# Order of the sync engine's input loads: projection, router and normalisation weights issued among the patch loads

A Trainium2 kernel in raw Bass, reviewed for correctness before it was run.

## The reference

~~~python
import numpy as np
import jax
import jax.numpy as jnp
def _softmax(x, axis=-1):
    return jax.nn.softmax(x, axis=axis)
def _gelu(x):
    return jax.nn.gelu(x, approximate=True)
def _silu(x):
    return jax.nn.silu(x)
def _sigmoid(x):
    return jax.nn.sigmoid(x)
def _layernorm(x, axis=-1, eps=1e-05):
    m = jnp.mean(x, axis=axis, keepdims=True)
    v = jnp.var(x, axis=axis, keepdims=True)
    return (x - m) / jnp.sqrt(v + eps)
def _scatter_add(tgt, idx, src, axis=0):
    return tgt.at[idx].add(src)
def _segment_sum(src, seg, n):
    return jax.ops.segment_sum(src, seg, n)
kernel_name = 'mk_early_fusion_d1_tok_img1024_r4_b84700'
def setup_inputs(seed: int=0):
    np.random.seed(seed)
    _w = jnp.asarray
    def _rec_inputs():
        import jax
        import jax.numpy as jnp
        _rk = jax.random.key(seed)
        x = -0.00016672 + 0.999947 * jax.random.normal(jax.random.fold_in(_rk, 1), (32, 3, 96, 96), jnp.float32)
        txt = -1.44135e-05 + 0.554504 * jax.random.normal(jax.random.fold_in(_rk, 2), (32, 32, 256), jnp.float32)
        return (x, txt)
    x, txt = _rec_inputs()
    def _L0_tok_setup():
        import jax, jax.numpy as jnp
        import numpy as np
        P = 16
        def _patchify(x):
            B, C, H, W = x.shape
            gh, gw = (H // P, W // P)
            x = x.reshape(B, C, gh, P, gw, P)
            x = x.transpose(0, 2, 4, 1, 3, 5)
            return x.reshape(B, gh * gw, C * P * P)
        key = jax.random.key(seed)
        k1, k2, k3, k4, k5 = jax.random.split(key, 5)
        B, C, S = (64, 3, 96)
        lin_in, lout = (P * P * C, 256)
        n_patches = (S // P) ** 2
        return {'x': jax.random.normal(k1, (B, C, S, S), dtype=jnp.float32), 'W': jax.random.normal(k2, (lout, lin_in), dtype=jnp.float32) * 0.02, 'b': jax.random.normal(k3, (lout,), dtype=jnp.float32) * 0.02, 'class_token': jax.random.normal(k4, (1, 1, lout), dtype=jnp.float32) * 0.02, 'pos_embedding': jax.random.normal(k5, (1, n_patches + 1, lout), dtype=jnp.float32) * 0.02}
    _L0_tok_all = _L0_tok_setup()
    _L0_tok_in = {k: v for k, v in _L0_tok_all.items() if k in ('W', 'b', 'class_token', 'pos_embedding')}
    del _L0_tok_all
    def _L0_attn_setup():
        import jax, jax.numpy as jnp
        import numpy as np
        B, T, C = (2, 512, 256)
        LAT = 64
        N_HEAD = 16
        HEAD_DIM = C // N_HEAD
        SCALE = 1.0 / np.sqrt(HEAD_DIM).astype(np.float32)
        key = jax.random.key(seed)
        ks = jax.random.split(key, 9)
        s_in = 0.02
        return {'x': jax.random.normal(ks[0], (B, T, C), dtype=jnp.float32), 'wq_lat': jax.random.normal(ks[1], (C, LAT), dtype=jnp.float32) * s_in, 'wk_lat': jax.random.normal(ks[2], (C, LAT), dtype=jnp.float32) * s_in, 'wv_lat': jax.random.normal(ks[3], (C, LAT), dtype=jnp.float32) * s_in, 'wq_heads': jax.random.normal(ks[4], (LAT, C), dtype=jnp.float32) * s_in, 'wk_heads': jax.random.normal(ks[5], (LAT, C), dtype=jnp.float32) * s_in, 'wv_heads': jax.random.normal(ks[6], (LAT, C), dtype=jnp.float32) * s_in, 'w_proj': jax.random.normal(ks[7], (C, C), dtype=jnp.float32) * s_in, 'b_proj': jnp.zeros((C,), dtype=jnp.float32)}
    _L0_attn_all = _L0_attn_setup()
    _L0_attn_in = {k: v for k, v in _L0_attn_all.items() if k in ('wq_lat', 'wk_lat', 'wv_lat', 'wq_heads', 'wk_heads', 'wv_heads', 'w_proj', 'b_proj')}
    del _L0_attn_all
    def _L0_ffn_setup():
        import jax, jax.numpy as jnp
        import numpy as np
        B, S, D, H, E = (64, 256, 256, 64, 8)
        EPS = 1e-05
        key = jax.random.key(seed)
        ks = jax.random.split(key, 8)
        x = jax.random.normal(ks[0], (B, S, D), jnp.float32)
        return {'x': x, 'ln_g': jnp.ones((D,), jnp.float32), 'ln_b': jnp.zeros((D,), jnp.float32), 'bn_g': jnp.ones((D,), jnp.float32), 'bn_b': jnp.zeros((D,), jnp.float32), 'bn_mean': jax.random.normal(ks[1], (D,), jnp.float32) * 0.01, 'bn_var': jnp.ones((D,), jnp.float32), 'Wr': jax.random.normal(ks[2], (D, E), jnp.float32) * 0.02, 'br': jnp.zeros((E,), jnp.float32), 'W_down': jax.random.normal(ks[3], (E, D, H), jnp.float32) * 0.02, 'b_down': jnp.zeros((E, H), jnp.float32), 'W_up': jax.random.normal(ks[4], (E, H, D), jnp.float32) * 0.02, 'b_up': jnp.zeros((E, D), jnp.float32)}
    _L0_ffn_all = _L0_ffn_setup()
    _L0_ffn_in = {k: v for k, v in _L0_ffn_all.items() if k in ('ln_g', 'ln_b', 'bn_g', 'bn_b', 'bn_mean', 'bn_var', 'Wr', 'br', 'W_down', 'b_down', 'W_up', 'b_up')}
    del _L0_ffn_all
    return {'x': x, 'txt': txt, 'L0_tok_W': _L0_tok_in['W'], 'L0_tok_b': _L0_tok_in['b'], 'L0_tok_class_token': _L0_tok_in['class_token'], 'L0_tok_pos_embedding': _L0_tok_in['pos_embedding'], 'L0_attn_wq_lat': _L0_attn_in['wq_lat'], 'L0_attn_wk_lat': _L0_attn_in['wk_lat'], 'L0_attn_wv_lat': _L0_attn_in['wv_lat'], 'L0_attn_wq_heads': _L0_attn_in['wq_heads'], 'L0_attn_wk_heads': _L0_attn_in['wk_heads'], 'L0_attn_wv_heads': _L0_attn_in['wv_heads'], 'L0_attn_w_proj': _L0_attn_in['w_proj'], 'L0_attn_b_proj': _L0_attn_in['b_proj'], 'L0_ffn_ln_g': _L0_ffn_in['ln_g'], 'L0_ffn_ln_b': _L0_ffn_in['ln_b'], 'L0_ffn_bn_g': _L0_ffn_in['bn_g'], 'L0_ffn_bn_b': _L0_ffn_in['bn_b'], 'L0_ffn_bn_mean': _L0_ffn_in['bn_mean'], 'L0_ffn_bn_var': _L0_ffn_in['bn_var'], 'L0_ffn_Wr': _L0_ffn_in['Wr'], 'L0_ffn_br': _L0_ffn_in['br'], 'L0_ffn_W_down': _L0_ffn_in['W_down'], 'L0_ffn_b_down': _L0_ffn_in['b_down'], 'L0_ffn_W_up': _L0_ffn_in['W_up'], 'L0_ffn_b_up': _L0_ffn_in['b_up']}
def reference(x, txt, L0_tok_W, L0_tok_b, L0_tok_class_token, L0_tok_pos_embedding, L0_attn_wq_lat, L0_attn_wk_lat, L0_attn_wv_lat, L0_attn_wq_heads, L0_attn_wk_heads, L0_attn_wv_heads, L0_attn_w_proj, L0_attn_b_proj, L0_ffn_ln_g, L0_ffn_ln_b, L0_ffn_bn_g, L0_ffn_bn_b, L0_ffn_bn_mean, L0_ffn_bn_var, L0_ffn_Wr, L0_ffn_br, L0_ffn_W_down, L0_ffn_b_down, L0_ffn_W_up, L0_ffn_b_up):
    import jax
    import jax.numpy as jnp
    def _L0_tok_ref(x, W, b, class_token, pos_embedding):
        import jax, jax.numpy as jnp
        import numpy as np
        P = 16
        def _patchify(x):
            B, C, H, W = x.shape
            gh, gw = (H // P, W // P)
            x = x.reshape(B, C, gh, P, gw, P)
            x = x.transpose(0, 2, 4, 1, 3, 5)
            return x.reshape(B, gh * gw, C * P * P)
        patches = _patchify(x)
        proj = jnp.einsum('bnk,dk->bnd', patches, W) + b
        B = x.shape[0]
        cls = jnp.broadcast_to(class_token, (B, 1, proj.shape[-1]))
        out = jnp.concatenate([cls, proj], axis=1) + pos_embedding
        return out
    def _L0_attn_ref(x, wq_lat, wk_lat, wv_lat, wq_heads, wk_heads, wv_heads, w_proj, b_proj):
        import jax, jax.numpy as jnp
        import numpy as np
        B, T, C = (2, 512, 256)
        LAT = 64
        N_HEAD = 16
        HEAD_DIM = C // N_HEAD
        SCALE = 1.0 / np.sqrt(HEAD_DIM).astype(np.float32)
        Bx, Tx, Cx = x.shape
        q = x @ wq_lat @ wq_heads
        k = x @ wk_lat @ wk_heads
        v = x @ wv_lat @ wv_heads
        q = q.reshape(Bx, Tx, N_HEAD, HEAD_DIM).transpose(0, 2, 1, 3)
        k = k.reshape(Bx, Tx, N_HEAD, HEAD_DIM).transpose(0, 2, 1, 3)
        v = v.reshape(Bx, Tx, N_HEAD, HEAD_DIM).transpose(0, 2, 1, 3)
        att = jnp.einsum('bhqd,bhkd->bhqk', q, k) * SCALE
        causal = jnp.tril(jnp.ones((Tx, Tx), dtype=bool))
        att = jnp.where(causal[None, None], att, -jnp.inf)
        att = jax.nn.softmax(att, axis=-1)
        y = jnp.einsum('bhqk,bhkd->bhqd', att, v)
        y = y.transpose(0, 2, 1, 3).reshape(Bx, Tx, Cx)
        return y @ w_proj + b_proj
    def _L0_ffn_ref(x, ln_g, ln_b, bn_g, bn_b, bn_mean, bn_var, Wr, br, W_down, b_down, W_up, b_up):
        import jax, jax.numpy as jnp
        import numpy as np
        B, S, D, H, E = (64, 256, 256, 64, 8)
        EPS = 1e-05
        mu = jnp.mean(x, axis=-1, keepdims=True)
        var = jnp.var(x, axis=-1, keepdims=True)
        z = (x - mu) * jax.lax.rsqrt(var + EPS) * ln_g + ln_b
        z_sent = jnp.mean(z, axis=1)
        z_bn = (z_sent - bn_mean) * jax.lax.rsqrt(bn_var + EPS) * bn_g + bn_b
        probs = jax.nn.softmax(z_bn @ Wr + br, axis=-1)
        idx = jnp.argmax(probs, axis=-1)
        gate = jnp.take_along_axis(probs, idx[:, None], axis=1)[:, 0]
        h = jax.nn.relu(jnp.einsum('bsd,bdh->bsh', z, W_down[idx]) + b_down[idx][:, None, :])
        y = jnp.einsum('bsh,bhd->bsd', h, W_up[idx]) + b_up[idx][:, None, :]
        return y * gate[:, None, None]
    h = _L0_tok_ref(x, L0_tok_W, L0_tok_b, L0_tok_class_token, L0_tok_pos_embedding)
    h = jnp.concatenate([h, txt], axis=1)
    h = h + _L0_attn_ref(_layernorm(h, axis=-1), L0_attn_wq_lat, L0_attn_wk_lat, L0_attn_wv_lat, L0_attn_wq_heads, L0_attn_wk_heads, L0_attn_wv_heads, L0_attn_w_proj, L0_attn_b_proj)
    h = h + _L0_ffn_ref(_layernorm(h, axis=-1), L0_ffn_ln_g, L0_ffn_ln_b, L0_ffn_bn_g, L0_ffn_bn_b, L0_ffn_bn_mean, L0_ffn_bn_var, L0_ffn_Wr, L0_ffn_br, L0_ffn_W_down, L0_ffn_b_down, L0_ffn_W_up, L0_ffn_b_up)
    return h
_drawn_inputs = setup_inputs
def setup_inputs(seed=0):
    import zlib
    import numpy as np
    out = dict(_drawn_inputs(seed))
    spreads = {'L0_attn_b_proj': (0.0, 0.347),
     'L0_ffn_ln_g': (1.0, 0.6),
     'L0_ffn_ln_b': (0.0, 0.33),
     'L0_ffn_bn_g': (1.0, 0.6),
     'L0_ffn_bn_b': (0.0, 0.8),
     'L0_ffn_bn_var': (1.0, 0.6),
     'L0_ffn_br': (0.0, 0.1),
     'L0_ffn_b_down': (0.0, 2.0),
     'L0_ffn_b_up': (0.0, 2.0)}
    factors = {'L0_tok_class_token': 8.0,
     'L0_attn_wq_lat': 8.0,
     'L0_attn_wk_lat': 8.0,
     'L0_attn_wv_lat': 7.645,
     'L0_attn_wq_heads': 8.0,
     'L0_attn_wk_heads': 8.0,
     'L0_attn_wv_heads': 7.895,
     'L0_attn_w_proj': 7.928,
     'L0_ffn_bn_mean': 8.0,
     'L0_ffn_W_down': 6.095,
     'L0_ffn_W_up': 4.874}
    for name, (base, spread) in spreads.items():
        noise = np.random.default_rng([zlib.crc32(name.encode()), seed]).standard_normal(out[name].shape)
        drawn = base * np.exp(spread * noise) if base else spread * noise
        out[name] = jnp.asarray(drawn.astype(out[name].dtype))
    for name, factor in factors.items():
        out[name] = (out[name] * factor).astype(out[name].dtype)
    return out
~~~

## The kernel before

This version passed the check below.

Parts that the change does not touch are left out, as marked.

~~~python
from contextlib import ExitStack
import numpy as np
import concourse.bass as bass
from concourse import mybir
ALU = mybir.AluOpType
ACT = mybir.ActivationFunctionType
F32 = mybir.dt.float32
BF16 = mybir.dt.bfloat16
I32 = mybir.dt.int32
U32 = mybir.dt.uint32
AX_X = mybir.AxisListType.X
ds = bass.ds
P = 128
B = 32
NPATCH, NTXT = 36, 32
T = 1 + NPATCH + NTXT
TP = T + 1
C = 256
KC = C // P
KX = 3 * 16 * 16 // P
RT = 4
NPT, NTT = NPATCH // RT, NTXT // RT
NT = NPT + NTT
assert (NT + 1) % 3 == 0
HEADS, HD, LAT = 16, 16, 64
HH = P // HD
HQ = 4
HC = HQ * TP
VS = P // HQ
G = 4
GN = G * TP
NG = B // G
EXPERTS, HID = 8, 64
EPS = 1e-5
NEG = -1e30
WDN = KC * HID + 1
WPK = WDN + C
def early_fusion(nc, patches, wtok, txt, pos_rows, tok_b, cls_tok, pos_cls, w_lat_qv, w_lat_k, w_heads_q,
                 w_heads_k, w_heads_v, w_proj, b_proj, cols, w_router, b_router, experts, out):
    with ExitStack() as ctx:
        def sb(name, shape, dt=F32):
            return ctx.enter_context(nc.sbuf_tensor(name, shape, dt))
        def sem(name):
            return ctx.enter_context(nc.semaphore(name))
        ident = sb("ident", [P, P])
        ident_bf = sb("ident_bf", [TP, TP], BF16)
        mask = sb("mask", [TP, HQ, TP], BF16)
        head_of_row = sb("head_of_row", [P, HH])
        seq_of_row = sb("seq_of_row", [P, B])
        h0 = sb("h0", [P, NT, C])
        h0c = sb("h0c", [B, C])
        xT = sb("xT", [P, KC, B * TP])
        qT = sb("qT", [P, KC, B * TP])
        kT = sb("kT", [P, KC, B * TP])
        yT = sb("yT", [P, KC, B * TP])
        v = sb("v", [TP, B, C])
        zT, h1T = xT, qT
        oT = kT[:, :, :].rearrange("p k n -> p (k n)")[:, 0:NG * KC * G * T]\
            .rearrange("p (g k n) -> p g k n", g=NG, k=KC)
        wlqv = sb("wlqv", [P, KC, P])
        wlk = sb("wlk", [P, KC, P])
        whq = sb("whq", [LAT, C])
        whk = sb("whk", [LAT, C])
        whv = sb("whv", [P, C])
        latqv = sb("latqv", [P, GN])
        latk = sb("latk", [P, GN])
        wp = sb("wp", [P, KC, C])
        bp = sb("bp", [P, C])
        tokb = sb("tokb", [P, C])
        colp = sb("colp", [P, 6, KC])
        eps_col = sb("eps_col", [P, 1])
        eps2_col = sb("eps2_col", [P, 1])
        bn_scale = sb("bn_scale", [P, KC])
        bn_tmp = sb("bn_tmp", [P, KC])
        zs_scale = sb("zs_scale", [P, KC])
        zs_shift = sb("zs_shift", [P, KC])
        wr = sb("wr", [P, KC, EXPERTS])
        br = sb("br", [B, EXPERTS])
        wall = sb("wall", [P, EXPERTS, WPK])
        wsel = sb("wsel", [P, G, WPK])
        hid = sb("hid", [HID + 1, G, T])
        xh = sb("xh", [P, 3, 2, C])
        xhc = sb("xhc", [B, C])
        st = sb("st", [P, 3, 2, 6])
        mv = sb("mv", [P, 3, 2, 2])
        sd = sb("sd", [P, 3, 2])
        rs = sb("rs", [P, 3, 2])
        ytile = sb("ytile", [P, 3, KC, P])
        h1 = sb("h1", [P, 3, C])
        zh = sb("zh", [P, 3, C])
        area = sb("area", [P, KX * C + 3 * KX * P + NPT * C])
        wt = area[:, 0:KX * C].rearrange("p (k n) -> p k n", k=KX)
        xin = area[:, KX * C:KX * C + 3 * KX * P].rearrange("p (s k n) -> p s k n", s=3, k=KX)
        posb = area[:, KX * C + 3 * KX * P:].rearrange("p (j n) -> p j n", j=NPT)
        at = 0
        def piece(rows, dims):
            nonlocal at
            n = int(np.prod(dims))
            flat = area[0:rows, at:at + n]
            at += n
            names = " ".join("abcd"[:len(dims)])
            return flat.rearrange(f"p ({names}) -> p {names}", **dict(zip("abcd", dims)))
        kblk = piece(P, (KC, 2, HQ, TP))
        dif = piece(TP, (KC, 2, HQ, TP))
        prob = piece(TP, (KC, 2, HQ, TP))
        qs = piece(P, (2, KC, TP))
        vs = piece(TP, (2, HEADS, VS))
        yraw = piece(P, (KC, 2, TP))
        mx = sb("mx", [TP, KC, 2, HQ])
        rc = sb("rc", [TP, HEADS])
        yn = sb("yn", [TP, C])
        zbn = sb("zbn", [P, KC, B])
        lg = sb("lg", [B, EXPERTS])
        top = sb("top", [B, 8])
        ntop = sb("ntop", [B, 1])
        ex = sb("ex", [B, EXPERTS])
        exs = sb("exs", [B, 1])
        exr = sb("exr", [B, 1])
        pr = sb("pr", [B, EXPERTS])
        ptop = sb("ptop", [B, 8])
        pidx = sb("pidx", [B, 8], U32)
        gate_col = sb("gate_col", [B, P])
        idx_col = sb("idx_col", [B, 1])
        gate = sb("gate", [P, B])
        table_probe = sb("table_probe", [1, 1])
        idx = sb("idx", [1, B], I32)
        ps = ctx.enter_context(nc.psum_tensor("ps", [P, 8, 512], F32))
        l_pos, l_pos_rest, l_tokb, l_cls = (sem(n) for n in
                                                   ("l_pos", "l_pos_rest", "l_tokb", "l_cls"))
        l_wt = [sem(f"l_wt{h}") for h in range(2)]
        l_txt = [sem(f"l_txt{h}") for h in range(2)]
        l_x = [sem(f"l_x{t}") for t in range(3)]
        l_wattn, l_wproj, l_cols, l_wall = (sem(n) for n in ("l_wattn", "l_wproj", "l_cols", "l_wall"))
        consts, posb_done, bproj_done = sem("consts"), sem("posb_done"), sem("bproj_done")
        mask_done, vs_ones, hid_ones = sem("mask_done"), sem("vs_ones"), sem("hid_ones")
        patch_mm, h_added, stats_a, aggr_a, sqrt_a, recip_a, norm_a, xpose_a, xT_done = (
            sem(n) for n in ("patch_mm", "h_added", "stats_a", "aggr_a", "sqrt_a", "recip_a", "norm_a",
                             "xpose_a", "xT_done"))
        cls_dve, cls_sqrt, cls_x, bn_dve = sem("cls_dve"), sem("cls_sqrt"), sem("cls_x"), sem("bn_dve")
        latqv_mm, latk_mm, latqv_cp, latk_cp, v_mm, q_mm, k_mm, q_cp, k_cp, v_cpa, v_cpd = (
            sem(n) for n in ("latqv_mm", "latk_mm", "latqv_cp", "latk_cp", "v_mm", "q_mm", "k_mm", "q_cp",
                             "k_cp", "v_cpa", "v_cpd"))
        qs_done, kblk_done, vs_done, score_mm, max_done, sub_done, prob_xp, exp_done = (
            sem(n) for n in ("qs_done", "kblk_done", "vs_done", "score_mm", "max_done", "sub_done",
                             "prob_xp", "exp_done"))
        pv_mm, yraw_cp, yraw_xp, rec_done, ynorm, yT_xp, yT_cp = (
            sem(n) for n in ("pv_mm", "yraw_cp", "yraw_xp", "rec_done", "ynorm", "yT_xp", "yT_cp"))
        ytile_cp, proj_mm, h1_done, stats_c, aggr_c, sqrt_c, recip_c, zh_done, xpose_c, zT_cp, h1T_cp = (
            sem(n) for n in ("ytile_cp", "proj_mm", "h1_done", "stats_c", "aggr_c", "sqrt_c", "recip_c",
                             "zh_done", "xpose_c", "zT_cp", "h1T_cp"))
        r_dve, r_act, r_logit, r_bcast = sem("r_dve"), sem("r_act"), sem("r_logit"), sem("r_bcast")
        wdown_cp, wup_cp, down_mm, relu_done, up_mm, out_done, stored = (
            sem(n) for n in ("wdown_cp", "wup_cp", "down_mm", "relu_done", "up_mm", "out_done", "stored"))
        FILLED, IDENTITIES, PADDING = 6, 8, 13
        PROJ, XP = (0, 1, 7), (2, 3, 6)
        block = ctx.enter_context(nc.Block())
        @block.sync
        def _(sp):
            def load_patch(j, t):
                sp.dma_start(xin[:, t, :, :], patches[j, :, :, :]).then_inc(l_x[t], 16)
            load_patch(0, 0)
            sp.dma_start(wt[:, KX // 2:KX, :], wtok[:, KX // 2:KX, :]).then_inc(l_wt[1], 16)
            load_patch(1, 1)
            sp.dma_start(posb[:, 0:3, :], pos_rows[:, 0:3, :]).then_inc(l_pos, 16)
            load_patch(2, 2)
            sp.dma_start(posb[:, 3:NPT, :], pos_rows[:, 3:NPT, :]).then_inc(l_pos_rest, 16)
            sp.dma_start(colp[:, :, :], cols).then_inc(l_cols, 16)
            sp.dma_start(wr[:, :, :], w_router).then_inc(l_cols, 16)
            sp.dma_start(br[:, :], b_router).then_inc(l_cols, 16)
            sp.dma_start(wlqv[:, :, :], w_lat_qv).then_inc(l_wattn, 16)
            sp.dma_start(wlk[:, :, :], w_lat_k).then_inc(l_wattn, 16)
            sp.dma_start(whq[:, :], w_heads_q).then_inc(l_wattn, 16)
            sp.dma_start(whk[:, :], w_heads_k).then_inc(l_wattn, 16)
            sp.dma_start(whv[LAT:P, :], w_heads_v).then_inc(l_wattn, 16)
            sp.dma_start(wp[:, :, :], w_proj).then_inc(l_wproj, 16)
            sp.dma_start(bp[:, :], b_proj).then_inc(l_wproj, 16)
            for j in range(3, NPT):
                sp.wait_ge(patch_mm, j - 2)
                load_patch(j, j % 3)
            sp.dma_start(wall[:, :, :], experts).then_inc(l_wall, 16)
            with sp.Fori(0, NG) as i:
                sp.wait_ge(out_done, i * G + G)
                sp.dma_start(out[ds(i, 1), :, :].rearrange("o p n -> (o p) n"),
                             oT[:, ds(i, 1), :, :].rearrange("p o k n -> p (o k n)")).then_inc(stored, 16)
            sp.wait_ge(stored, 16 * NG)
        @block.gpsimd
        def _(pool):
            pool.memset(ident[:, :], 0.0).then_inc(consts, 1)
            pool.memset(ident_bf[:, :], 0.0).then_inc(consts, 1)
            pool.memset(head_of_row[:, :], 1.0).then_inc(consts, 1)
            pool.memset(seq_of_row[:, :], 1.0).then_inc(consts, 1)
            pool.memset(eps_col[:, :], EPS).then_inc(consts, 1)
            pool.memset(eps2_col[:, :], EPS * EPS).then_inc(consts, 1)
            pool.wait_ge(consts, FILLED)
            for m, n in ((ident, P), (ident_bf, TP)):
                pool.affine_select(out=m[:, :], in_=m[:, :], compare_op=ALU.not_equal, fill=1.0, base=0,
                                   pattern=[[-1, n]], channel_multiplier=1).then_inc(consts, 1)
            for n, (m, per, cnt) in enumerate(((head_of_row, HD, HH), (seq_of_row, RT, B))):
                pool.affine_select(out=m[:, :], in_=m[:, :], compare_op=ALU.is_ge, fill=0.0, base=0,
                                   pattern=[[-per, cnt]], channel_multiplier=1).then_inc(consts, 1)
                pool.wait_ge(consts, IDENTITIES + 1 + 2 * n)
                pool.affine_select(out=m[:, :], in_=m[:, :], compare_op=ALU.is_ge, fill=0.0, base=per - 1,
                                   pattern=[[per, cnt]], channel_multiplier=-1).then_inc(consts, 1)
            pad = xT[:, :, :].rearrange("p k (b t) -> p k b t", t=TP)[:, :, :, T:TP]
            pool.memset(pad, 0.0).then_inc(consts, 1)
            pool.wait_ge(l_pos, 16)
            pool.wait_ge(l_tokb, 16)
            for j in range(NPT):
                if j == 3:
                    pool.wait_ge(l_pos_rest, 16)
                pool.tensor_tensor(posb[:, j, :], posb[:, j, :], tokb[:, :], ALU.add).then_inc(posb_done, 1)
            pool.memset(mask[:, :, :], 0.0).then_inc(mask_done, 1)
            pool.wait_ge(mask_done, 1)
            pool.affine_select(out=mask[:, :, :], in_=mask[:, :, :], compare_op=ALU.is_ge, fill=NEG, base=0,
                               pattern=[[0, HQ], [-1, TP]], channel_multiplier=1).then_inc(mask_done, 1)
            pool.wait_ge(norm_a, NPT)
            pool.wait_ge(cls_x, 1)
            pool.wait_ge(l_wproj, 16 * 2)
            pool.memset(vs, 1.0).then_inc(vs_ones, 1)
            pool.tensor_tensor(h0[:, :, :], h0[:, :, :], bp[:, :].unsqueeze(1).to_broadcast([P, NT, C]),
                               ALU.add).then_inc(bproj_done, 1)
            pool.tensor_tensor(h0c[:, :], h0c[:, :], bp[0:B, :], ALU.add).then_inc(bproj_done, 1)
            def take_queries(b, t, first=False):
                if not first:
                    pool.wait_ge(score_mm, b * 2 - 2)
                pool.tensor_copy(qs[:, t, :, :], qT[:, :, ds(b * TP, TP)]).then_inc(qs_done, 1)
            def build_kblk(b, f, first=False):
                if not first:
                    pool.wait_ge(score_mm, b * 2 + f - 1)
                pool.tensor_tensor(
                    kblk[:, f, :, :, :].rearrange("p c h k -> p (c h) k"),
                    kT[:, f, ds(b * TP, TP)].unsqueeze(1).to_broadcast([P, HH, TP]),
                    head_of_row[:, :].unsqueeze(2).to_broadcast([P, HH, TP]), ALU.mult).then_inc(kblk_done, 1)
            def take_values(b, t, first=False):
                if not first:
                    pool.wait_ge(pv_mm, b * 2 - 2)
                pool.tensor_copy(vs[:, t, :, 0:HD],
                                 v[:, ds(b, 1), :].rearrange("p o (h d) -> p (o h) d", d=HD))\
                    .then_inc(vs_done, 1)
            pool.wait_ge(patch_mm, NPT)
            pool.wait_ge(q_cp, 1)
            pool.wait_ge(k_cp, 1)
            take_queries(0, 0, first=True)
            take_queries(1, 1, first=True)
            build_kblk(0, 0, first=True)
            build_kblk(0, 1, first=True)
            pool.wait_ge(q_cp, NG)
            pool.wait_ge(k_cp, NG)
            pool.wait_ge(v_cpa, NG)
            pool.wait_ge(v_cpd, NG)
            pool.wait_ge(vs_ones, 1)
            take_values(0, 0, first=True)
            build_kblk(1, 0)
            build_kblk(1, 1)
            take_values(1, 1, first=True)
            with pool.Fori(1, B // 2) as i:
                for t in range(2):
                    b = i * 2 + t
                    take_queries(b, t)
                    build_kblk(b, 0)
                    build_kblk(b, 1)
                    take_values(b, t)
            y4 = yT[:, :, :].rearrange("p k (b t) -> p k b t", t=TP)
            def gather_ytile(n, slot, b0=0, b1=B, done=True):
                cp = pool.tensor_copy(ytile[:, slot, :, b0 * RT:b1 * RT].rearrange("p k (b s) -> p k b s", s=RT),
                                      y4[:, :, b0:b1, ds(n * RT - RT + 1, RT)])
                if done:
                    cp.then_inc(ytile_cp, 1)
            pool.wait_ge(yT_cp, B - 4)
            for n in range(1, 4):
                gather_ytile(n, n % 3, 0, B - 4, done=False)
            pool.wait_ge(yT_cp, B)
            for n in range(1, 4):
                gather_ytile(n, n % 3, B - 4, B)
            with pool.Fori(1, NT // 3) as i:
                for t in range(3):
                    pool.wait_ge(proj_mm, i * 3 + t - 1)
                    gather_ytile(i * 3 + t + 1, (t + 1) % 3)
            for n in range(NT // 3 * 3 + 1, NT + 1):
                pool.wait_ge(proj_mm, n - 2)
                gather_ytile(n, n % 3)
            pool.wait_ge(l_wall, 16)
            pool.wait_ge(r_dve, 11)
            def pick(b, t):
                e = pool.value_load(idx[0:1, ds(b, 1)], min_val=0, max_val=EXPERTS - 1)
                pool.tensor_copy(wsel[:, t:t + 1, WDN:WPK], wall[:, ds(e, 1), WDN:WPK]).then_inc(wup_cp, 1)
            for t in range(G):
                pick(t, t)
            with pool.Fori(1, NG) as i:
                for t in range(G):
                    pool.wait_ge(up_mm, i * G + t - G + 1)
                    pick(i * G + t, t)
        @block.scalar
        def _(act):
            act.dma_start(wt[:, 0:KX // 2, :], wtok[:, 0:KX // 2, :]).then_inc(l_wt[0], 16)
            act.dma_start(h0c[:, :], cls_tok).then_inc(l_cls, 16)
            act.dma_start(xhc[:, :], pos_cls).then_inc(l_cls, 16)
            act.dma_start(tokb[:, :], tok_b).then_inc(l_tokb, 16)
            act.dma_start(h0[:, NPT:NPT + 2, :], txt[:, 0:2, :]).then_inc(l_txt[0], 16)
            act.dma_start(h0[:, NPT + 2:NT, :], txt[:, 2:NTT, :]).then_inc(l_txt[1], 16)
            x4 = xT[:, :, :].rearrange("p k (b t) -> p k b t", t=TP)
            act.wait_ge(consts, FILLED)
            act.activation(table_probe[:, :], eps_col[0:1, :], ACT.Sqrt)
            act.wait_ge(cls_dve, 3)
            act.activation(sd[0:B, 0, 0:1], mv[0:B, 0, 0, 1:2], ACT.Sqrt, bias=eps_col[0:B, :]).then_inc(cls_sqrt, 1)
            def evac_cls():
                act.wait_ge(xpose_a, 1)
                act.copy(x4[:, :, :, 0:1].rearrange("p k b o -> p k (b o)"),
                         ps[:, 6, 0:KC * B].rearrange("p (k b) -> p k b", k=KC)).then_inc(xT_done, 1)
            def evac_tiles(j, t, with_txt=True):
                act.wait_ge(xpose_a, j + 2)
                for u, at in ((0, 1), (1, 1 + NPATCH)):
                    if u and not with_txt:
                        continue
                    last = act.copy(
                        x4[:, :, :, j * RT + at:(j + 1) * RT + at],
                        ps[:, 3 + t, 2 * u * P:2 * (u + 1) * P].rearrange("p (k b s) -> p k b s", k=KC, s=RT))
                last.then_inc(xT_done, 1)
            def deviations(j, t):
                act.wait_ge(aggr_a, j + 1)
                nu = 2 if j < NTT else 1
                act.activation(sd[:, t, 0:nu], mv[:, t, 0:nu, 1], ACT.Sqrt, bias=eps_col[:, :]).then_inc(sqrt_a, 1)
            for j in range(NPT):
                deviations(j, j % 3)
                if j == 2:
                    evac_cls()
                if j > 1:
                    evac_tiles(j - 2, (j - 2) % 3)
            evac_tiles(NPT - 2, (NPT - 2) % 3)
            evac_tiles(NPT - 1, (NPT - 1) % 3, with_txt=False)
            act.wait_ge(bn_dve, 1)
            act.activation(bn_tmp[:, :], bn_scale[:, :], ACT.Sqrt).then_inc(cls_sqrt, 1)
            def latqv_out(g, first=False):
                act.wait_ge(latqv_mm, g + 1)
                if not first:
                    act.wait_ge(q_mm, g)
                act.copy(latqv[:, :], ps[:, 0, 0:GN]).then_inc(latqv_cp, 1)
            def qv_out(g):
                act.wait_ge(v_mm, g * 2 + 2)
                act.copy(v[:, ds(g * G + 2, 2), :],
                         ps[0:TP, 7, :].rearrange("p (b n) -> p b n", b=2)).then_inc(v_cpa, 1)
                act.wait_ge(q_mm, g + 1)
                act.activation(qT[:, :, ds(g * GN, GN)], ps[:, 2:4, 0:GN], ACT.Copy,
                               scale=float(HD) ** -0.5).then_inc(q_cp, 1)
            latqv_out(0, first=True)
            with act.Fori(0, NG - 1) as i:
                act.wait_ge(v_mm, i * 2 + 2)
                act.copy(v[:, ds(i * G + 2, 2), :],
                         ps[0:TP, 7, :].rearrange("p (b n) -> p b n", b=2)).then_inc(v_cpa, 1)
                latqv_out(i + 1)
                act.wait_ge(q_mm, i + 1)
                act.activation(qT[:, :, ds(i * GN, GN)], ps[:, 2:4, 0:GN], ACT.Copy,
                               scale=float(HD) ** -0.5).then_inc(q_cp, 1)
            qv_out(NG - 1)
            def exps(b, f, first=False):
                n = b * 2 + f
                if not first:
                    act.wait_ge(pv_mm, n - 1)
                for c in range(2):
                    act.wait_ge(prob_xp, n * 2 + c + 1)
                    act.activation(prob[:, f, c, :, :].rearrange("p h n -> p (h n)"), ps[0:TP, 4 + c, 0:HC],
                                   ACT.Exp).then_inc(exp_done, 1)
            def yraw_out(b, f, first=False):
                n = b * 2 + f
                act.wait_ge(pv_mm, n + 1)
                if not first:
                    act.wait_ge(yraw_xp, n - 1)
                act.copy(yraw[:, f, :, :].rearrange("p c n -> p (c n)"),
                         ps[:, 6, f * 2 * TP:(f + 1) * 2 * TP]).then_inc(yraw_cp, 1)
            def yT_out(b):
                act.wait_ge(yT_xp, b + 1)
                act.copy(yT[:, :, ds(b * TP, TP)],
                         ps[:, 6, HC:HC + KC * TP].rearrange("p (k n) -> p k n", k=KC)).then_inc(yT_cp, 1)
            act.wait_ge(patch_mm, NPT)
            exps(0, 0, first=True)
            exps(0, 1, first=True)
            yraw_out(0, 0, first=True)
            exps(1, 0)
            yraw_out(0, 1, first=True)
            exps(1, 1)
# ... lines 381 to 398 left out
            def evac_c(n, s, at, cnt):
                act.wait_ge(xpose_c, n + 1)
                for k in range(KC):
                    act.activation(z4[:, k, :, ds(at, cnt)],
                                   ps[:, XP[s], k * B * cnt:(k + 1) * B * cnt].rearrange("p (b s) -> p b s", s=cnt),
                                   ACT.Identity, bias=colp[:, 1, k:k + 1], scale=colp[:, 0, k:k + 1])\
                        .then_inc(zT_cp, 1)
                src = ps[:, XP[s], C:C + KC * B * cnt].rearrange("p (k b s) -> p k b s", k=KC, s=cnt)
# ... lines 407 to 440 left out
        def _(pe):
# ... lines 442 to 474 left out
            def latents(g, first=False):
# ... lines 476 to 478 left out
                for k in range(KC):
                    last = nc.tensor.matmul(ps[:, 0, 0:GN], wlqv[:, k, :], xT[:, k, cols_], start=(k == 0),
                                            stop=(k == KC - 1))
                last.then_inc(latqv_mm, 1)
                if not first:
                    pe.wait_ge(latk_cp, g)
                for k in range(KC):
                    last = nc.tensor.matmul(ps[:, 1, 0:GN], wlk[:, k, :], xT[:, k, cols_], start=(k == 0),
                                            stop=(k == KC - 1))
                last.then_inc(latk_mm, 1)
            def heads(g, first=False):
                pe.wait_ge(latqv_cp, g + 1)
                for u in range(2):
                    if not first:
                        pe.wait_ge((v_cpd, v_cpa)[u], g)
                    for w in range(2):
                        s = 2 * u + w
                        last = nc.tensor.matmul(ps[0:TP, 6 + u, w * C:(w + 1) * C],
                                                latqv[LAT:P, s * TP:(s + 1) * TP], whv[LAT:P, :],
                                                start=True, stop=True)
                    last.then_inc(v_mm, 1)
                if not first:
                    pe.wait_ge(q_cp, g)
                for k in range(KC):
                    last = nc.tensor.matmul(ps[:, 2 + k, 0:GN], whq[:, k * P:(k + 1) * P], latqv[0:LAT, :],
                                            start=True, stop=True)
                last.then_inc(q_mm, 1)
# ... lines 506 to 508 left out
                for k in range(KC):
                    last = nc.tensor.matmul(ps[:, 4 + k, 0:GN], whk[:, k * P:(k + 1) * P], latk[0:LAT, :],
                                            start=True, stop=True)
                last.then_inc(k_mm, 1)
            pe.wait_ge(l_wattn, 16 * 5)
            pe.wait_ge(xT_done, NPT + 1)
            pe.wait_ge(consts, PADDING)
# ... lines 516 to 616 left out
            def project(n, s, cls=False):
# ... lines 618 to 620 left out
                for k in range(KC):
                    lhsT = y4[:, k, :, 0] if cls else ytile[:, s, k, :]
                    last = nc.tensor.matmul(ps[0:rows, PROJ[s], 0:C], lhsT, wp[:, k, :], start=(k == 0),
                                            stop=(k == KC - 1))
                last.then_inc(proj_mm, 1)
# ... lines 626 to 639 left out
            pe.wait_ge(yT_cp, B)
            pe.wait_ge(l_wproj, 32)
            project(0, 0, cls=True)
            project(1, 1)
# ... lines 644 to 660 left out
            for k in range(KC):
                last = nc.tensor.matmul(ps[0:B, 0, 0:EXPERTS], zbn[:, k, :], wr[:, k, :], start=(k == 0),
                                        stop=(k == KC - 1))
            last.then_inc(r_logit, 1)
# ... lines 665 to 701 left out
        def _(dve):
# ... lines 703 to 739 left out
            for j in range(NPT):
                ln1(j, j % 3, first=(j < 3), with_txt=(j < NTT))
            dve.wait_ge(l_cols, 48)
            nc.vector.tensor_scalar(bn_scale[:, :], colp[:, 5, :], EPS, None, ALU.add).then_inc(bn_dve, 1)
            def latk_out(g, first=False):
                dve.wait_ge(latk_mm, g + 1)
                if not first:
                    dve.wait_ge(k_mm, g)
                nc.vector.tensor_copy(latk[0:LAT, :], ps[0:LAT, 1, 0:GN]).then_inc(latk_cp, 1)
            def kv_out(g):
                dve.wait_ge(v_mm, g * 2 + 1)
# ... lines 751 to 758 left out
            dve.wait_ge(bn_dve, 2)
            nc.vector.tensor_tensor(bn_scale[:, :], bn_scale[:, :], colp[:, 2, :], ALU.mult).then_inc(bn_dve, 1)
            nc.vector.tensor_tensor(zs_shift[:, :], colp[:, 1, :], colp[:, 4, :], ALU.subtract).then_inc(bn_dve, 1)
            dve.wait_ge(bn_dve, 4)
            nc.vector.scalar_tensor_tensor(zs_scale[:, :], bn_scale[:, :], 1.0 / T, colp[:, 0, :], ALU.mult,
                                           ALU.mult).then_inc(bn_dve, 1)
            nc.vector.tensor_tensor(bn_tmp[:, :], zs_shift[:, :], bn_scale[:, :], ALU.mult).then_inc(bn_dve, 1)
            dve.wait_ge(bn_dve, 6)
            nc.vector.tensor_tensor(zs_shift[:, :], bn_tmp[:, :], colp[:, 3, :], ALU.add).then_inc(bn_dve, 1)
            with dve.Fori(0, NG - 1) as i:
                kv_out(i)
# ... lines 770 to 849 left out
            dve.wait_ge(r_logit, 1)
            nc.vector.tensor_tensor(lg[:, :], ps[0:B, 0, 0:EXPERTS], br[:, :], ALU.add).then_inc(r_dve, 1)
            dve.wait_ge(r_dve, 2)
            nc.vector.max(top[:, :], lg[:, :]).then_inc(r_dve, 1)
# ... lines 854 to 890 left out
_OUT = (NG, P, KC * G * T)
def kernel(**inputs):
# ... lines 893 to 909 left out
    arrays = dict(
# ... lines 911 to 913 left out
        cls_tok=rows(a["L0_tok_class_token"], B), pos_cls=rows(pos[0], B),
        w_lat_qv=tiled(np.concatenate([a["L0_attn_wq_lat"], a["L0_attn_wv_lat"]], 1)),
        w_lat_k=tiled(np.concatenate([a["L0_attn_wk_lat"]] * 2, 1)), w_heads_q=a["L0_attn_wq_heads"], w_heads_k=a["L0_attn_wk_heads"],
        w_heads_v=a["L0_attn_wv_heads"], w_proj=tiled(a["L0_attn_w_proj"]), b_proj=rows(a["L0_attn_b_proj"], P),
        cols=np.stack([col(a["L0_ffn_" + n]) for n in ("ln_g", "ln_b", "bn_g", "bn_b", "bn_mean", "bn_var")], 1),
        w_router=tiled(a["L0_ffn_Wr"]), b_router=rows(a["L0_ffn_br"], B),
        experts=np.concatenate([down_, bd, up_], 2).transpose(1, 0, 2))
    nc = bacc.Bacc("TRN2", target_bir_lowering=False, num_devices=1)
    arrays = {f"in_{k}": con(v) for k, v in arrays.items()}
    args = [nc.dram_tensor(k, v.shape, F32, kind="ExternalInput").ap() for k, v in arrays.items()]
    out = nc.dram_tensor("out_rows", _OUT, F32, kind="ExternalOutput").ap()
# ... lines 925 to 930 left out
~~~

## The change

The patch loads feed the first matmul phase, while the attention, router and projection weights are wanted only after that phase. The change gathers the ten weight loads into a helper, `load_weights`, and issues it on the sync queue after the load of patch tile 4 instead of before tile 3. Tiles 3 and 4 then no longer queue behind weights that nothing needs yet. Semaphores, destinations and byte counts stay the same.

~~~diff
--- before.py
+++ after.py
@@ -157,27 +157,30 @@
         @block.sync
         def _(sp):
             def load_patch(j, t):
                 sp.dma_start(xin[:, t, :, :], patches[j, :, :, :]).then_inc(l_x[t], 16)
+            def load_weights():
+                sp.dma_start(colp[:, :, :], cols).then_inc(l_cols, 16)
+                sp.dma_start(wr[:, :, :], w_router).then_inc(l_cols, 16)
+                sp.dma_start(br[:, :], b_router).then_inc(l_cols, 16)
+                sp.dma_start(wlqv[:, :, :], w_lat_qv).then_inc(l_wattn, 16)
+                sp.dma_start(wlk[:, :, :], w_lat_k).then_inc(l_wattn, 16)
+                sp.dma_start(whq[:, :], w_heads_q).then_inc(l_wattn, 16)
+                sp.dma_start(whk[:, :], w_heads_k).then_inc(l_wattn, 16)
+                sp.dma_start(whv[LAT:P, :], w_heads_v).then_inc(l_wattn, 16)
+                sp.dma_start(wp[:, :, :], w_proj).then_inc(l_wproj, 16)
+                sp.dma_start(bp[:, :], b_proj).then_inc(l_wproj, 16)
             load_patch(0, 0)
             sp.dma_start(wt[:, KX // 2:KX, :], wtok[:, KX // 2:KX, :]).then_inc(l_wt[1], 16)
             load_patch(1, 1)
             sp.dma_start(posb[:, 0:3, :], pos_rows[:, 0:3, :]).then_inc(l_pos, 16)
             load_patch(2, 2)
             sp.dma_start(posb[:, 3:NPT, :], pos_rows[:, 3:NPT, :]).then_inc(l_pos_rest, 16)
-            sp.dma_start(colp[:, :, :], cols).then_inc(l_cols, 16)
-            sp.dma_start(wr[:, :, :], w_router).then_inc(l_cols, 16)
-            sp.dma_start(br[:, :], b_router).then_inc(l_cols, 16)
-            sp.dma_start(wlqv[:, :, :], w_lat_qv).then_inc(l_wattn, 16)
-            sp.dma_start(wlk[:, :, :], w_lat_k).then_inc(l_wattn, 16)
-            sp.dma_start(whq[:, :], w_heads_q).then_inc(l_wattn, 16)
-            sp.dma_start(whk[:, :], w_heads_k).then_inc(l_wattn, 16)
-            sp.dma_start(whv[LAT:P, :], w_heads_v).then_inc(l_wattn, 16)
-            sp.dma_start(wp[:, :, :], w_proj).then_inc(l_wproj, 16)
-            sp.dma_start(bp[:, :], b_proj).then_inc(l_wproj, 16)
             for j in range(3, NPT):
                 sp.wait_ge(patch_mm, j - 2)
                 load_patch(j, j % 3)
+                if j == 4:
+                    load_weights()
             sp.dma_start(wall[:, :, :], experts).then_inc(l_wall, 16)
             with sp.Fori(0, NG) as i:
                 sp.wait_ge(out_done, i * G + G)
                 sp.dma_start(out[ds(i, 1), :, :].rearrange("o p n -> (o p) n"),
~~~

## The check

The check is the build for the chip, then a run in the instruction-level simulator with its race detector on. The run must end, and the outputs must be finite and agree with the reference within bounds. The ways it can end:

A. it passes
B. a data race: two accesses to the same memory (SBUF, PSUM or DRAM) that nothing orders, a PSUM bank conflict among them
C. a semaphore race: a wait that different increments can meet, or an increment or clear that is not ordered with a wait and can change what the wait sees
D. deadlock or hang: instructions wait on each other for ever, whether the build finds the cycle, the simulator stops, or the run times out
E. NaN or inf turns up in an output or on the way
F. wrong values: finite, but they differ from the reference by more than the check allows
G. a read of memory that was never written or still holds another tile's data, or an access out of bounds
H. the build refuses the kernel: no space, an operand or instruction that the hardware rules do not allow, or a check of the builder such as low-precision accumulation
I. the chip stops the program with an error

## The review, before the run

**Deadlock through the later issue point.** This is the place that deserves the least trust. The ten loads now sit behind `sp.wait_ge(patch_mm, j - 2)` for j = 3 and j = 4, so they need `patch_mm` to reach 2. If the second patch matmul, or anything it waits for, needs a weight, the kernel hangs. The visible waits on the moved semaphores are these:
- DVE has `dve.wait_ge(l_cols, 48)`, after the whole `for j in range(NPT)` loop of `ln1`.
- PE has `pe.wait_ge(l_wattn, 16 * 5)`, next to `xT_done >= NPT + 1` and ahead of the latents. `pe.wait_ge(l_wproj, 32)` comes after `yT_cp >= B`.
- Pool has `pool.wait_ge(l_wproj, 16 * 2)`, after `pool.wait_ge(norm_a, NPT)`. The `posb` additions that feed the early tiles come before it in program order.
- ACT waits on none of the three directly. It reaches `act.wait_ge(bn_dve, 1)` only after all tile evacuations.

Patch tiles 0 and 1 need `l_x[0]`, `l_x[1]`, both halves of `wt` and the constants. Any recycling of their PSUM goes through DVE, which needs `posb`, `tokb` and `txt`. Those loads keep their places: `l_pos` and `l_pos_rest` are still issued before the loop, and the rest are on the ACT queue. There is no cycle.

**Counts.** `l_cols` gets three increments of 16 for a wait of 48. `l_wattn` gets five, for 80. `l_wproj` gets two, for 32. `if j == 4` tests a Python integer in an unrolled `range(3, 36)`, so the helper runs exactly once. Each wait asks for the full total, so arrival order among the DMAs cannot satisfy it early.

**Patch slot reuse.** `load_patch(j, j % 3)` still waits for `patch_mm >= j - 2`, meaning the matmul of tile j-3, the previous user of that slot, is done. Tile 5 is issued after ten weight DMAs, which costs only time. A second increment on `l_x[t]` is issued only after PE has consumed the first load, so two loads in flight never share a count.

**Destinations.** `colp`, `wr`, `br`, `wlqv`, `wlk`, `whq`, `whk`, `whv`, `wp` and `bp` are each their own `sb(...)` tensor. None is a view of `area`, `xT`, `qT` or `kT`, and no visible memset touches them. The later writes therefore overwrite nothing live.

**Readers without a direct wait.** `evac_c` on ACT reads `colp`. ACT has waited for `bn_dve >= 1`, which DVE raises after `l_cols >= 48`. PE reads `wr` with `zbn`, which DVE produces after that same wait. DVE's own reads of `br` and `colp` follow it too. If in-queue order covered any hidden reader, most of that cover remains: tiles 5 to 35 and `wall` still follow the weights on the same queue.

**Area overlay.** `vs` starts at column 3640 of `area`, inside `xin` slot 2 (3072 to 3840), and runs into `posb`. Its memset follows `norm_a >= NPT`, so every patch and position row has been consumed. `kblk` lies over `wt` and its first build follows `patch_mm >= NPT`. The change touches neither chain.

**Python scope.** `load_weights` closes over `sp`, over parameters such as `cols` and `w_router`, and over the enclosing tensors. It assigns none of these names, so no name becomes an unbound local.

**Shapes, numerics, hardware rules.** All ten `dma_start` calls have unchanged operands and stay on the sync queue. Fewer DMAs are outstanding at the start than before. No arithmetic changes.

**Remaining doubt.** The early part of the PE program is not shown. A weight wait there would hang, but the PE waits on these semaphores are visible in later phases, where the weights are used.

Chances: A 95%, B 1.5%, C 0.5%, D 1.5%, E 0.2%, F 0.5%, G 0.4%, H 0.3%, I 0.1%.

Forecast: A.

## The result

The version passed the check.

## Which parts matter

Each of these was run through the same check:

- the change without its part at lines 167 to 176 (from `sp.dma_start(colp[:, :, :], cols).then_inc(l_cols, 16)`) of the kernel before: failed with a data race ("RaceCondition: Single-core race (core 0) / WRITE(colp) without proper synchronization with prior op WRITE(colp) that updates l_cols to 16, but this WRITE only waited on l_cols >= 0. Both are SDMA packets (numbered per (queue, engine) ring, over the whole run, in the order their producers registered them): prior is packets on HWDGE queue of SP (qSPDynamicHW) engines 0,1,2,3,4,5,6,7,8,9,10,11,12,13,14,15 (#6 on engine 0); current is packets on HWDGE queue of SP (qSPDynamicHW) engines 0,1,2,3,4,5,6,7,8,9,10,11,12,13,14,15 (#18 on engine 0): same ring (engin")
- the change without its part at lines 180 to 180 (from `sp.dma_start(wall[:, :, :], experts).then_inc(l_wall, 16)`) of the kernel before: deadlocked ("DeadlockException: Deadlock detected! / simulate(): machine quiescent with 18 timeline(s) still parked — deadlock: /   core 0 I-1017: parked on SemWait { wait: SyncWait { sync_type: semaphore, id: 111, ant_name: Some("l_wattn"), wait_mode: sem_ge_imm, wait_value: Some(80), wait_reg: None }, receive_overhead_ns: 12 }")

## Why

**Issue point against first use.** The move could hang if a weight were needed before the loads are issued. The call sits in trip j = 4 of `for j in range(3, NPT):`, after `sp.wait_ge(patch_mm, j - 2)`, so it needs `patch_mm` to reach 2. The first printed waiter of each engine stands later than that in its own engine's program:

- PE has `pe.wait_ge(l_wattn, 16 * 5)`, just before `pe.wait_ge(xT_done, NPT + 1)`.
- DVE has `dve.wait_ge(l_cols, 48)` after all nine `ln1` calls (`NPT` is 36 // 4 = 9).
- Pool has `pool.wait_ge(l_wproj, 16 * 2)` after the nine `posb` additions and after `pool.wait_ge(norm_a, NPT)`. A Pool stalled there cannot hold back the patch phase.

So no printed wait holds the patch phase behind these semaphores, and the weights wait only on the patch phase. The full version ran to its end.

**The call is the only producer.** Without the two lines that call the helper, the run deadlocked with a timeline parked on `l_wattn` at `wait_value: Some(80)`. The waiter is the PE wait above. There is no cycle behind that wait: the five loads that raise `l_wattn` exist only inside `load_weights`, and nothing ran it. Pool's `l_wproj` wait and DVE's `l_cols` wait lose their producers in the same way, though the printed message names neither.

**Each load must be issued once.** With the old ten loads left in place, the detector reported a race between two writes of `colp`. The packet numbers match the code. Six loads precede the old `colp` load, making it #6. The nine other weight loads and patch loads 3 and 4 follow, making the helper's `colp` load #18.

Between the two, the sync engine waits only for `patch_mm`, which says nothing about `l_cols`. Hence "only waited on l_cols >= 0". Both were on the same queue and the detector still did not count them as ordered. The Trainium skill's page "DMA: Bandwidth & Descriptors" likewise says that a shared queue or engine does not order the writes of two DMAs.

A second copy would also raise `l_cols` to 96. The tool text does not report that; not run as a separate case.

**Counts.** In the passing version `l_cols` gets 3 × 16 = 48, `l_wattn` 5 × 16 = 80 and `l_wproj` 2 × 16 = 32. These are exactly the values awaited, so a wait passes only when all its loads have landed. `j` is a Python integer in an unrolled loop, so `if j == 4:` holds in one trip.

**Buffers.** Each destination is its own `sb(...)` tensor and none is a view of `area`. A later arrival therefore overwrites nothing live. The patch slots keep their guard, the same `patch_mm` wait before each `load_patch` in the loop.

**A slip that would break it.** Had the call been placed after the output loop, `sp.wait_ge(out_done, i * G + G)` would come before the loads in sync order. The first outputs need the attention weights, so sync and PE would wait on each other. Not run.

**Not settled.** No run shows whether the move saves time, or whether another trip than j = 4 would be better.

## On a chip

The pass does not show how much earlier patch tiles 3 and 4 arrive on a chip, or whether the ten weight loads now delay tile 5. The Trainium skill's page "DMA: Bandwidth & Descriptors" says that DMAs from all issuing engines share the same 16 DMA engines and interleave, so the gain needs a measurement. Nothing shown suggests a difference in results.

## The review in hindsight

The forecast was right. The deciding step placed each wait on `l_cols`, `l_wattn` and `l_wproj` in its engine's program and compared it with the need for `patch_mm` to reach 2. The exact counts of 48, 80 and 32, together with "the helper runs exactly once", name the property that both partial runs break: ten loads issued twice gave the race, and ten loads issued never gave the deadlock.

One sentence is weak: "If in-queue order covered any hidden reader, most of that cover remains". The position of a load in a queue alone is not something a reader on another engine may rely on. The race report lists two writes on one queue as unordered. The argument did not need that sentence, because the readers it could name were already covered by `l_cols >= 48`, by way of `bn_dve` for ACT and `zbn` for PE.

Two of the review's numbers are wrong, without effect on the forecast. `NPT` is `NPATCH // RT` = 36 // 4 = 9, so the loop is `range(3, 9)` and not `range(3, 36)`, and the patch tiles behind the weights are 5 to 8 and not 5 to 35.

## What to carry to other kernels

When loads are moved to a later point, list the waits that precede the new issue point and the first wait on each moved semaphore in every engine, and check that nothing the former needs stands behind the latter. Then count how many times each load is issued: a run with the old copy left in raced on `colp`, and a run with the call missing parked on `l_wattn` at 80. Two DMAs that write the same bytes need a completion wait between them even on one queue, as the Trainium skill's page "DMA: Bandwidth & Descriptors" says and the race report shows.
